# Softmax denominators inverted once per head, spread over partitions, and broadcast back through a DRAM scratch in the attention tail

A Trainium2 kernel in raw Bass, reviewed for correctness before it was run.

## The reference

~~~python
import numpy as np
import jax
import jax.numpy as jnp
def _softmax(x, axis=-1):
    return jax.nn.softmax(x, axis=axis)
def _gelu(x):
    return jax.nn.gelu(x, approximate=True)
def _silu(x):
    return jax.nn.silu(x)
def _sigmoid(x):
    return jax.nn.sigmoid(x)
def _layernorm(x, axis=-1, eps=1e-05):
    m = jnp.mean(x, axis=axis, keepdims=True)
    v = jnp.var(x, axis=axis, keepdims=True)
    return (x - m) / jnp.sqrt(v + eps)
def _scatter_add(tgt, idx, src, axis=0):
    return tgt.at[idx].add(src)
def _segment_sum(src, seg, n):
    return jax.ops.segment_sum(src, seg, n)
kernel_name = 'mk_prb_d1_jaxref_r4_e6b66f'
def setup_inputs(seed: int=0):
    np.random.seed(seed)
    _w = jnp.asarray
    def _L0_attn_setup():
        import jax, jax.numpy as jnp
        import numpy as np
        N_HEAD = 16
        R = 8
        THRESHOLD = 0.1
        def _causal_attention(Q, K, V):
            D = Q.shape[-1]
            scores = jnp.einsum('bhqd,bhkd->bhqk', Q, K) / jnp.sqrt(jnp.asarray(D, Q.dtype))
            T = Q.shape[2]
            causal = jnp.tril(jnp.ones((T, T), dtype=bool))
            scores = jnp.where(causal, scores, jnp.asarray(-jnp.inf, scores.dtype))
            probs = jax.nn.softmax(scores, axis=-1)
            return jnp.einsum('bhqk,bhkd->bhqd', probs, V)
        key = jax.random.key(seed)
        k1, k2, k3 = jax.random.split(key, 3)
        B, T, C = (2, 512, 512)
        fused_dim = 3 * C
        x = jax.random.normal(k1, (B, T, C), dtype=jnp.float32)
        W_attn = jax.random.normal(k2, (fused_dim, C), dtype=jnp.float32) * (1.0 / np.sqrt(C))
        W_proj = jax.random.normal(k3, (C, C), dtype=jnp.float32) * (1.0 / np.sqrt(C))
        w_std = jnp.ones((N_HEAD,), dtype=jnp.float32) * 0.5
        w_rec = jnp.ones((N_HEAD,), dtype=jnp.float32) * 0.3
        return {'x': x, 'W_attn': W_attn, 'W_proj': W_proj, 'w_std': w_std, 'w_rec': w_rec}
    _L0_attn_in = _L0_attn_setup()
    def _L0_ffn_setup():
        import jax, jax.numpy as jnp
        import numpy as np
        B, S, H, I = (1, 64, 512, 1536)
        def _quantized_matmul(x, w, scale):
            wq = w.astype(jnp.float8_e4m3fn).astype(x.dtype)
            y = jnp.einsum('bsi,io->bso', x, wq)
            return y * scale
        key = jax.random.key(seed)
        ks = jax.random.split(key, 7)
        return {'x': jax.random.normal(ks[0], (B, S, H), dtype=jnp.float32), 'gate_w': jax.random.normal(ks[1], (H, I), dtype=jnp.float32) * 0.02, 'up_w': jax.random.normal(ks[2], (H, I), dtype=jnp.float32) * 0.02, 'down_w': jax.random.normal(ks[3], (I, H), dtype=jnp.float32) * 0.02, 'gate_scale': jax.random.uniform(ks[4], (I,), dtype=jnp.float32, minval=0.5, maxval=1.5), 'up_scale': jax.random.uniform(ks[5], (I,), dtype=jnp.float32, minval=0.5, maxval=1.5), 'down_scale': jax.random.uniform(ks[6], (H,), dtype=jnp.float32, minval=0.5, maxval=1.5)}
    _L0_ffn_in = _L0_ffn_setup()
    _d = {'L0_attn_x': _L0_attn_in['x'], 'L0_attn_W_attn': _L0_attn_in['W_attn'], 'L0_attn_W_proj': _L0_attn_in['W_proj'], 'L0_attn_w_std': _L0_attn_in['w_std'], 'L0_attn_w_rec': _L0_attn_in['w_rec'], 'L0_ffn_gate_w': _L0_ffn_in['gate_w'], 'L0_ffn_up_w': _L0_ffn_in['up_w'], 'L0_ffn_down_w': _L0_ffn_in['down_w'], 'L0_ffn_gate_scale': _L0_ffn_in['gate_scale'], 'L0_ffn_up_scale': _L0_ffn_in['up_scale'], 'L0_ffn_down_scale': _L0_ffn_in['down_scale']}
    _x0 = _d['L0_attn_x']
    _d['L0_attn_x'] = jax.random.normal(jax.random.fold_in(jax.random.key(seed), 1), (1, 4096, 512), dtype=_x0.dtype)
    del _x0
    return _d
def reference(L0_attn_x, L0_attn_W_attn, L0_attn_W_proj, L0_attn_w_std, L0_attn_w_rec, L0_ffn_gate_w, L0_ffn_up_w, L0_ffn_down_w, L0_ffn_gate_scale, L0_ffn_up_scale, L0_ffn_down_scale):
    def _L0_attn_ref(x, W_attn, W_proj, w_std, w_rec):
        import jax, jax.numpy as jnp
        import numpy as np
        N_HEAD = 16
        R = 8
        THRESHOLD = 0.1
        def _causal_attention(Q, K, V):
            D = Q.shape[-1]
            scores = jnp.einsum('bhqd,bhkd->bhqk', Q, K) / jnp.sqrt(jnp.asarray(D, Q.dtype))
            T = Q.shape[2]
            causal = jnp.tril(jnp.ones((T, T), dtype=bool))
            scores = jnp.where(causal, scores, jnp.asarray(-jnp.inf, scores.dtype))
            probs = jax.nn.softmax(scores, axis=-1)
            return jnp.einsum('bhqk,bhkd->bhqd', probs, V)
        B, T, C = x.shape
        H = N_HEAD
        head_dim = C // H
        D_std = head_dim - R
        q_std_end = H * D_std
        k_std_end = q_std_end + H * D_std
        v_end = k_std_end + C
        q_low_end = v_end + H * R
        fused = jnp.einsum('btc,fc->btf', x, W_attn)
        def split_heads(a, d):
            return a.reshape(B, T, H, d).transpose(0, 2, 1, 3)
        Q_std = split_heads(fused[..., :q_std_end], D_std)
        K_std = split_heads(fused[..., q_std_end:k_std_end], D_std)
        V = split_heads(fused[..., k_std_end:v_end], head_dim)
        Q_low = split_heads(fused[..., v_end:q_low_end], R)
        K_low = split_heads(fused[..., q_low_end:], R)
        use_ra = (w_rec > THRESHOLD).reshape(1, H, 1, 1)
        ws = jnp.sqrt(jnp.clip(w_std, 1e-08, None)).reshape(1, H, 1, 1)
        wr = jnp.sqrt(jnp.clip(w_rec, 1e-08, None)).reshape(1, H, 1, 1)
        Qf_low = jnp.where(use_ra, wr * K_low, ws * Q_low)
        Kf_low = jnp.where(use_ra, wr * Q_low, ws * K_low)
        Qf = jnp.concatenate([ws * Q_std, Qf_low], axis=-1)
        Kf = jnp.concatenate([ws * K_std, Kf_low], axis=-1)
        out = _causal_attention(Qf, Kf, V)
        out = out.transpose(0, 2, 1, 3).reshape(B, T, C)
        return jnp.einsum('btc,oc->bto', out, W_proj)
    def _L0_ffn_ref(x, gate_w, up_w, down_w, gate_scale, up_scale, down_scale):
        import jax, jax.numpy as jnp
        import numpy as np
        B, S, H, I = (1, 64, 512, 1536)
        def _quantized_matmul(x, w, scale):
            wq = w.astype(jnp.float8_e4m3fn).astype(x.dtype)
            y = jnp.einsum('bsi,io->bso', x, wq)
            return y * scale
        gate = jax.nn.silu(_quantized_matmul(x, gate_w, gate_scale))
        up = _quantized_matmul(x, up_w, up_scale)
        fuse = gate * up
        return _quantized_matmul(fuse, down_w, down_scale)
    x = L0_attn_x
    xn = _layernorm(x, axis=-1)
    x = x + _L0_attn_ref(xn, L0_attn_W_attn, L0_attn_W_proj, L0_attn_w_std, L0_attn_w_rec) + _L0_ffn_ref(xn, L0_ffn_gate_w, L0_ffn_up_w, L0_ffn_down_w, L0_ffn_gate_scale, L0_ffn_up_scale, L0_ffn_down_scale)
    return x
_drawn_inputs = setup_inputs
def setup_inputs(seed=0):
    import zlib
    import numpy as np
    out = dict(_drawn_inputs(seed))
    spreads = {'L0_attn_w_std': (0.5, 0.2), 'L0_attn_w_rec': (0.30000001192092896, 0.6)}
    factors = {}
    for name, (base, spread) in spreads.items():
        noise = np.random.default_rng([zlib.crc32(name.encode()), seed]).standard_normal(out[name].shape)
        drawn = base * np.exp(spread * noise) if base else spread * noise
        out[name] = jnp.asarray(drawn.astype(out[name].dtype))
    for name, factor in factors.items():
        out[name] = (out[name] * factor).astype(out[name].dtype)
    return out
~~~

## The kernel before

This version passed the check below.

Parts that the change does not touch are left out, as marked.

~~~python
import math
import concourse.bass as bass
from concourse import mybir
from contextlib import ExitStack
F32 = mybir.dt.float32
F16 = mybir.dt.float16
BF16 = mybir.dt.bfloat16
F8 = mybir.dt.float8e4
ALU = mybir.AluOpType
ACT = mybir.ActivationFunctionType
AX = mybir.AxisListType
P = 128
T = 4096
C = 512
H = 16
D = C // H
R = 8
DS = D - R
I = 1536
CC = C // P
IT = I // P
QT = 512
NT = T // QT
TB = QT // P
NB = T // P
ROWS = 3 * D
THRESHOLD = 0.1
EPS = 1e-5
MASKED = -1e30
LIFT = 18 * math.log(2.0) * math.sqrt(D)
EXP_SCALE = 1.0 / math.sqrt(D)
XN_SCALE = 256.0
W_TOP = 4096.0
FUSE_TOP = 32768.0
FP8_SLACK = 1.0625
NQK = 2 * CC
NACC = NQK + 2 * TB
NPRE = 3 * CC
PAIR_PARTS = ((0, 0), (0, 1), (1, 0))
def token_phase(nc, a, keep, scratch):
    with ExitStack() as ctx:
        sem = lambda name: ctx.enter_context(nc.semaphore(name))
        sb = lambda name, shape, dt: ctx.enter_context(nc.sbuf_tensor(name, shape, dt))
# ... lines 44 to 79 left out
        ps = [ctx.enter_context(nc.psum_tensor(f"tok_ps{n}", [P, QT], F32)) for n in range(8)]
# ... lines 81 to 142 left out
        def _(sp):
# ... lines 144 to 156 left out
            with sp.Fori(0, NT) as t:
                for n in range(NQK):
                    sp.wait_ge(qk_low, t * NQK + (n + 1))
                    for part in (0, 1):
                        sp.dma_start(scratch["qk"][n // CC, part, (n % CC) * P:(n % CC + 1) * P,
                                                   bass.ds(t * QT, QT)],
                                     qk_part[:, n % 2, part, :]).then_inc(qk_saved[n % 2], 16)
                for b in range(TB):
                    sp.wait_ge(v_low, t * TB + (b + 1))
# ... lines 166 to 168 left out
                    if b % 2 == 1:
                        sp.wait_ge(kd_ready, t * CC + (b + 1))
                        for part in (0, 1):
                            sp.dma_start(scratch["kd"][part, b // 2 * 2 * P:(b // 2 + 1) * 2 * P,
                                                       bass.ds(t * (QT // 2), QT // 2)]
                                         .rearrange("(c p) t -> p c t", p=P),
                                         kd_part[:, part, :, :]).then_inc(kd_saved, 16)
            sp.wait_ge(kd_saved, NT * 64)
            for k in (0, 1):
                sp.wait_ge(qk_saved[k], (NT * (NQK // 2) + 1) * 32)
                sp.wait_ge(v_saved[k], (NT * (TB // 2) + 1) * 16)
        @block.gpsimd
        def _(pool):
            for name in ("ident", "ident16", "mask_kq", "mask_qk"):
                nc.gpsimd.memset(keep[name][:, :], 0.0).then_inc(const_zero, 1)
            pool.wait_ge(const_zero, 4)
            for name in ("ident", "ident16"):
                m = keep[name][:, :]
# ... lines 187 to 193 left out
            nc.gpsimd.memset(v_parts[:, :, :, 3, :], 1.0).then_inc(const_done, 1)
            pool.wait_ge(peak_ready, 1)
            nc.gpsimd.partition_all_reduce(peak[:, 1, 0:3], peak[:, 0, 0:3], P,
                                           bass.bass_isa.ReduceOp.max).then_inc(peak_all, 1)
            def block_differences(t, c, first=False):
# ... lines 199 to 201 left out
                by_pair = lambda x: x.rearrange("p (j q) -> p j q", q=P)
                pool.wait_ge(qk_low, t * NQK + (n + 1))
                if not (first and c == 0):
                    pool.wait_ge(kd_ready, m)
                wide, high = by_pair(kd_wide[:, :]), by_pair(kd_part[:, 0, c % 2, :])
                nc.gpsimd.tensor_tensor(wide, even[:, 0, :, :], odd[:, 0, :, :], ALU.subtract)\
                    .then_inc(kd_step, 1)
                pool.wait_ge(kd_step, t * (4 * CC) + (4 * c + 1))
                nc.gpsimd.tensor_tensor(wide, wide, even[:, 1, :, :], ALU.add).then_inc(kd_step, 1)
                pool.wait_ge(kd_step, t * (4 * CC) + (4 * c + 2))
                if c % 2 == 0 and not (first and c == 0):
                    pool.wait_ge(kd_saved, t * 64 + c // 2 * 32)
                nc.gpsimd.tensor_tensor(high, wide, odd[:, 1, :, :], ALU.subtract).then_inc(kd_step, 1)
                pool.wait_ge(kd_step, t * (4 * CC) + (4 * c + 3))
                nc.gpsimd.tensor_tensor(wide, wide, odd[:, 1, :, :], ALU.subtract).then_inc(kd_step, 1)
                pool.wait_ge(kd_step, t * (4 * CC) + (4 * c + 4))
                nc.gpsimd.tensor_tensor(kd_part[:, 1, c % 2, :], kd_wide[:, :], kd_part[:, 0, c % 2, :],
                                        ALU.subtract).then_inc(kd_ready, 1)
            for n in range(1, NPRE, 2):
                pool.wait_ge(slab_cast, n + 1)
                nc.gpsimd.tensor_copy(slab_target(n), stage8[:, n % 2, :]).then_inc(wide_pool, 1)
                for c in {CC - 1: (0,), CC + 1: (1,), CC + 3: (2, 3)}.get(n, ()):
                    block_differences(0, c, first=True)
                if n == 2 * CC + 1:
                    pool.wait_ge(peak_ready, 2)
                    nc.gpsimd.partition_all_reduce(peak[:, 1, 3:7], peak[:, 0, 3:7], P,
                                                   bass.bass_isa.ReduceOp.max).then_inc(peak_all, 1)
# ... lines 229 to 232 left out
        def _(pe):
# ... lines 234 to 243 left out
            def tile(t, first=False, last=False):
# ... lines 245 to 272 left out
                for i in range(IT):
                    for k in (0, 1):
                        if i >= 2:
                            pe.wait_ge(fuse_ready if k else silu_ready, t * IT + (i - 1))
                        for c in range(CC):
                            for part in (0, 1):
                                mm = nc.tensor.matmul(gu[k][i % 2][:, :],
# ... lines 280 to 282 left out
                                                      stop=(c == CC - 1 and part == 1))
                        mm.then_inc(up_ready if k else gate_ready, 1)
                if first:
                    pe.wait_ge(wide_act, NPRE // 2)
# ... lines 287 to 614 left out
PAIR_WIDTH = 2 * (QT // P)
def max_chunks():
    chunks = []
    for r in range(NB):
# ... lines 619 to 623 left out
        if r % TB == TB - 1:
            chunks.append(([r - 2, r], None, 2, False))
    return chunks
PAIRS = score_pairs()
CHUNKS = max_chunks()
NPAIR = len(PAIRS)
NIT = 2 * NPAIR
NCHUNK = len(CHUNKS)
PAIRED = [c for c in range(NCHUNK) if CHUNKS[c][3]]
NPAIRED = len(PAIRED)
paired_before = lambda c: sum(1 for p in PAIRED if p < c)
HALVES = [(c, diff) for c in range(NCHUNK) for diff in (True, False) if CHUNKS[c][3] or not diff]
HALF_AT = {half: h for h, half in enumerate(HALVES)}
BANKS = 3
MAXIMA = NB // PAIR_WIDTH + 1
FIRST_SLOT = 4
LAST_SLOT = NPAIR - 6
PV_LAG = 2
OUT_LAG = 1
NP_BUF = 6
PACE = 2.3
LOADS = 9 * 16
RING = 2
HALF = H // 2
LAST_IT = HALF - 1
def width_of(n):
    return sum(st[3] for st in PAIRS[n % NPAIR][1])
def chunk_slots():
    blocks_of = lambda chunk: len(chunk[0]) * chunk[2]
    span = [width_of(n) if FIRST_SLOT <= n < LAST_SLOT else 0 for n in range(NPAIR)]
    total, done, slot, slots = sum(blocks_of(c) for c in CHUNKS), 0, FIRST_SLOT, []
    for chunk in CHUNKS:
        while (done + blocks_of(chunk) / 2) * sum(span) >= total * sum(span[:slot + 1]) and slot < LAST_SLOT - 1:
            slot += 1
        slots.append(slot)
        done += blocks_of(chunk)
    return slots
CHUNK_SLOT = chunk_slots()
def chunks_at(slot):
    return [c for c in range(NCHUNK) if CHUNK_SLOT[c] == slot]
def in_last_head(n, last):
    return last and n >= NPAIR
def split_of(n, last=False):
    width = width_of(n)
    if in_last_head(n, last):
        return min(width, 512)
    searched = sum((CHUNKS[c][2] * P // 2 if CHUNKS[c][3] else QT) + 100 for c in chunks_at(n % NPAIR))
    split = int((searched + width) / (1 + PACE)) // 32 * 32
    return width if width - split < 64 else split
def dve_before(n, last=False):
    return sum(1 for m in range(n) if width_of(m) > split_of(m, last))
NDVE = dve_before(NIT)
def tile_end(i):
    return (i + 1) * (i + 2) - 1
def tile_due(i):
    return tile_end(i) + 9 if i >= 0 else 0
def unit_slot(u):
    i, c = divmod(u, CC)
    return tile_due(i - 1) + (c + 1) * (tile_due(i) - tile_due(i - 1)) // CC
NUNIT = NT * CC
units_in = lambda slot: [u for u in range(NUNIT) if unit_slot(u) == slot]
pieces_in = lambda slot: [(i, slot - tile_due(i) - 3) for i in range(NT) if 0 <= slot - tile_due(i) - 3 < TB]
TAIL = tile_due(NT - 1) + 3 + TB + 1
def attention_phase(nc, a, keep, scratch, out):
    with ExitStack() as ctx:
        sem = lambda name: ctx.enter_context(nc.semaphore(name))
        sb = lambda name, shape, dt: ctx.enter_context(nc.sbuf_tensor(name, shape, dt))
        q_sb = [sb(f"q_sb{k}", [P, T], F16) for k in (0, 1)]
        k_sb = [sb(f"k_sb{k}", [P, T], F16) for k in (0, 1)]
        v_sb = [sb(f"v_sb{k}", [P, NB, P], BF16) for k in (0, 1)]
        probs = sb("probs", [P, NP_BUF, 2 * QT], F32)
        probs_low = sb("probs_low", [P, NP_BUF, 2 * QT], F16)
        out_sb = sb("out_sb", [P, 2, QT], F32)
        kd_sb = [sb(f"kd_sb{k}", [P, T // 2], F16) for k in (0, 1)]
        ticket = sb("ticket", [1, 4], F32)
        row_max = sb("row_max", [P, NB, MAXIMA], F32)
        excess = sb("excess", [P, 2, QT], F32)
        head_max = sb("head_max", [P, NB], F32)
        shift = sb("shift", [NB, P], F16)
        w_raw = probs[:, :, :].rearrange("p b q -> p (b q)")[:, 0:CC * C]
        w_proj = sb("w_proj_sb", [P, 2, CC, C], F16)
        w_peak = sb("w_peak", [P, 2], F32)
        w_factor = sb("w_factor", [P, 3], F32)
        parts = sb("parts", [P, RING, 4, QT], F32)
        attn = excess
        attn_part = sb("attn_part", [P, 2, 2, CC, QT], F16)
        scores = [ctx.enter_context(nc.psum_tensor(f"scores{n}", [P, QT], F32)) for n in range(BANKS)]
        search = [ctx.enter_context(nc.psum_tensor(f"search{n}", [P, QT], F32)) for n in range(BANKS)]
        out_ps = [ctx.enter_context(nc.psum_tensor(f"out_ps{n}", [P, QT], F32)) for n in (0, 1)]
        probs_high = probs[:, :, :].rearrange("p b q -> p (b q)").bitcast(BF16)\
            .rearrange("p (b q two) -> p b q two", b=NP_BUF, two=2)
        filled = sem("filled")
        qk_loaded = [sem("qk_loaded0"), sem("qk_loaded1")]
        v_loaded = [sem("v_loaded0"), sem("v_loaded1")]
        shift_loaded = [sem("shift_loaded0"), sem("shift_loaded1")]
        scores_ready = sem("scores_ready")
        exp_done = sem("exp_done")
        low_pool = sem("low_pool")
        low_dve = sem("low_dve")
        pv_done = sem("pv_done")
        out_copied = sem("out_copied")
        out_saved = [sem("out_saved0"), sem("out_saved1")]
        diff_ready = sem("diff_ready")
        search_ready = sem("search_ready")
        excess_ready = sem("excess_ready")
        search_used = sem("search_used")
        max_ready = sem("max_ready")
        max_turned = sem("max_turned")
        shift_ready = sem("shift_ready")
        w_in = sem("w_in")
        peak_ready = sem("peak_ready")
        peak_all = sem("peak_all")
        w_step = sem("w_step")
        w_high = sem("w_high")
        w_split = sem("w_split")
        parts_in = [sem(f"parts_in{k}") for k in range(RING)]
        parts_added = sem("parts_added")
        out_step = sem("out_step")
        attn_ready = sem("attn_ready")
        attn_high = sem("attn_high")
        attn_low = sem("attn_low")
        proj_ready = sem("proj_ready")
        y_ready = sem("y_ready")
        y_saved = sem("y_saved")
        block = ctx.enter_context(nc.Block())
        def bank_of(base, c, diff):
            banks = search + scores if base is first else search
            return banks[HALF_AT[c, diff] % len(banks)]
        def wait_bank(pe, base, c, diff):
            before = HALF_AT[c, diff] - (2 * BANKS if base is first else BANKS)
            if before >= 0:
                last, was_diff = HALVES[before]
                if was_diff:
                    pe.wait_ge(excess_ready, base["paired"] + (paired_before(last) + 1))
                else:
                    pe.wait_ge(search_used, base["chunk"] + (last + 1))
        def pe_search_diff(pe, base, b, c):
            (r,), j, blocks, _ = CHUNKS[c]
            if c == 0:
                pe.wait_ge(qk_loaded[b], base["loads"][b])
                if base is not first:
                    pe.wait_ge(shift_ready, base["head"])
            wait_bank(pe, base, c, True)
# ... lines 767 to 770 left out
        def pe_search(pe, base, b, c):
            rows, j, blocks, paired = CHUNKS[c]
            bank = bank_of(base, c, False)
            wait_bank(pe, base, c, False)
            if paired:
                (r,), width = rows, blocks * P // 2
                odd = k_sb[b][0:ROWS, j * P:(j + blocks) * P]\
                    .rearrange("p (j two q) -> p j two q", two=2, q=P)[:, :, 1, :]
                mm = nc.tensor.matmul(bank[:, 0:width].rearrange("p (j q) -> p j q", q=P),
                                      q_sb[b][0:ROWS, r * P:(r + 1) * P], odd, start=True, stop=True)
            else:
                width = blocks * P
                for x, r in enumerate(rows):
                    nc.tensor.matmul(bank[:, x * width:(x + 1) * width], q_sb[b][0:ROWS, r * P:(r + 1) * P],
                                     k_sb[b][0:ROWS, (r + 1) * P - width:(r + 1) * P], start=True, stop=False)
# ... lines 786 to 788 left out
        def act_search(act, base, c):
            width, n = CHUNKS[c][2] * P // 2, paired_before(c)
            act.wait_ge(diff_ready, base["paired"] + (n + 1))
            if n >= 2:
                act.wait_ge(search_used, base["chunk"] + (PAIRED[n - 2] + 1))
            elif base is not first:
                act.wait_ge(search_used, base["chunk"] - (NCHUNK - PAIRED[n - 2] - 1))
            nc.scalar.activation(excess[:, n % 2, 0:width], bank_of(base, c, True)[:, 0:width], ACT.Relu)\
                .then_inc(excess_ready, 1)
        def dve_search(dve, base, c):
            rows, j, blocks, paired = CHUNKS[c]
            bank = bank_of(base, c, False)
            dve.wait_ge(search_ready, base["chunk"] + (c + 1))
# ... lines 802 to 828 left out
        def sp_load(sp, head, b):
            rows = bass.ds(head * D, D)
            for at, part in ((0, 0), (1, 0), (2, 1)):
                sp.dma_start(q_sb[b][at * D:(at + 1) * D, :], scratch["qk"][0, part, rows, :])\
                    .then_inc(qk_loaded[b], 16)
            for at, part in ((0, 0), (1, 1), (2, 0)):
                sp.dma_start(k_sb[b][at * D:(at + 1) * D, :], scratch["qk"][1, part, rows, :])\
                    .then_inc(qk_loaded[b], 16)
                sp.dma_start(kd_sb[b][at * D:(at + 1) * D, :], scratch["kd"][part, rows, :])\
                    .then_inc(qk_loaded[b], 16)
        def sp_load_v(sp, head, b):
            sp.dma_start(v_sb[b][:, :, :], scratch["v"].rearrange("(n p) h m -> p n h m", p=P)
                         [:, :, bass.ds(head, 1), :].rearrange("p n h m -> p n (h m)"))\
                .then_inc(v_loaded[b], 16)
        def search_base(it, s):
            b = 1 - s
            return {"chunk": it * (2 * NCHUNK) + (s + 1) * NCHUNK,
                    "paired": (it * 2 + (s + 1)) * NPAIRED, "head": it * 2 + (s + 1),
                    "loads": {b: it * LOADS + (1 if s == 0 else 2) * LOADS},
                    "shifts": {s: it * 16 + 16}}
        first = {"chunk": 0, "paired": 0, "head": 0, "loads": {0: LOADS}, "shifts": {1: 0}}
        @block.gpsimd
        def _(pool):
            for b in (0, 1):
                nc.gpsimd.memset(k_sb[b][ROWS:ROWS + 1, :], 1.0).then_inc(filled, 1)
                pool.wait_ge(filled, b + 1)
            nc.gpsimd.memset(row_max[:, :, :], MASKED).then_inc(filled, 1)
            pool.wait_ge(peak_ready, 1)
            nc.gpsimd.partition_all_reduce(w_peak[:, 1:2], w_peak[:, 0:1], P,
                                           bass.bass_isa.ReduceOp.max).then_inc(peak_all, 1)
            def low_part(it, n, last=False):
                steps = 1 if split_of(n, last) <= PAIRS[n % NPAIR][1][0][3] else 2
                pool.wait_ge(exp_done, it * (2 * NIT) + (2 * n + steps))
                pool.wait_ge(pv_done, it * NIT + (n + 1))
                width = split_of(n, last)
                nc.gpsimd.tensor_tensor(probs_low[:, n % NP_BUF, 0:width], probs[:, n % NP_BUF, 0:width],
                                        probs_high[:, n % NP_BUF, 0:width, 1], ALU.subtract)\
                    .then_inc(low_pool, 1)
            with pool.Fori(0, LAST_IT) as it:
                for n in range(NIT):
                    low_part(it, n)
            for n in range(NPAIR):
                low_part(LAST_IT, n, last=True)
            for slot in range(TAIL):
                if slot < NPAIR:
                    low_part(LAST_IT, NPAIR + slot, last=True)
                for u in units_in(slot + 1):
                    pool.wait_ge(parts_in[u % RING], 16 * (u // RING + 1))
                    nc.gpsimd.tensor_tensor(parts[:, u % RING, 0, :], parts[:, u % RING, 0, :],
                                            parts[:, u % RING, 1, :], ALU.add).then_inc(parts_added, 1)
        @block.tensor
        def _(pe):
            pe.sem_inc(pv_done, NP_BUF)
            pe.wait_ge(filled, 3)
            for c in range(NCHUNK):
                if CHUNKS[c][3]:
                    pe_search_diff(pe, first, 0, c)
                pe_search(pe, first, 0, c)
            pe_turn(pe, first)
            def score_step(it, n, x):
                head, k = divmod(n, NPAIR)
                s, m = head % 2, 2 * n + x
                if k == 0 and x == 0:
                    pe.wait_ge(shift_loaded[s], it * 16 + (head // 2 + 1) * 16)
                if m >= BANKS:
                    pe.wait_ge(exp_done, it * (2 * NIT) + (m + 1 - BANKS))
                i, steps = PAIRS[k]
                j, q0, _, width, diag = steps[x]
                bank = scores[m % BANKS]
                mm = nc.tensor.matmul(bank[:, 0:width], k_sb[s][0:ROWS + 1, j * P:(j + 1) * P],
                                      q_sb[s][0:ROWS + 1, i * QT + q0:(i + 1) * QT],
                                      start=True, stop=not diag)
                if diag:
                    mm = nc.tensor.matmul(bank[:, 0:P], keep["ident16"][:, :],
                                          keep["mask_kq"][:, :], start=False, stop=True)
                mm.then_inc(scores_ready, 1)
            def product_step(it, n, x, last=False):
# ... lines 906 to 910 left out
                if x == 0:
# ... lines 912 to 916 left out
                    if width_of(n) > split_of(n, last):
                        pe.wait_ge(low_dve, it * NDVE + (dve_before(n, last) + 1))
                for part in (0, 1):
                    rhs = (probs_high[:, n % NP_BUF, col:col + width, 1] if part == 0
                           else probs_low[:, n % NP_BUF, col:col + width])
                    mm = nc.tensor.matmul(out_ps[tile % 2][:, q0:QT], v_sb[s][:, j, :], rhs,
                                          start=(j == 0 and part == 0),
                                          stop=(j == TB * (i + 1) - 1 and part == 1))
                if x == len(steps) - 1:
                    mm.then_inc(pv_done, 1)
            def slot(it, n, last=False):
                head, k = divmod(n, NPAIR)
                base = search_base(it, head) if head < 2 and not (last and head == 1) else None
                work = chunks_at(k) if base else []
                halves = [half for half in HALVES if half[0] in work]
                cuts = [0] + [(len(halves) * x + 2) // 3 for x in (1, 2, 3)]
                for x in (0, 1, 2):
                    if x < 2 and (n + 1 < NIT or not last):
                        score_step(it, n + 1, x)
                    for c, diff in halves[cuts[x]:cuts[x + 1]]:
# ... lines 937 to 950 left out
            for n in range(NPAIR, NPAIR + TAIL):
# ... lines 952 to 956 left out
                for i, b in pieces_in(n - NPAIR):
# ... lines 958 to 964 left out
                    for c in range(CC):
                        for p, (ap, wp) in enumerate(PAIR_PARTS):
                            mm = nc.tensor.matmul(search[m % 2][:, :],
                                                  attn_part[:, i % 2, ap, c, b * P:(b + 1) * P],
                                                  w_proj[:, wp, c, :], start=(c == 0 and p == 0),
                                                  stop=(c == CC - 1 and p == 2))
                    mm.then_inc(proj_ready, 1)
        @block.vector
        def _(dve):
# ... lines 974 to 979 left out
            dve.wait_ge(w_step, 1)
            nc.vector.reciprocal(w_factor[:, 0:1], w_factor[:, 1:2]).then_inc(w_step, 1)
            nc.vector.tensor_tensor(w_factor[:, 2:3], w_factor[:, 1:2], keep["v_scale"][:, 1:2], ALU.mult)\
                .then_inc(w_step, 1)
# ... lines 984 to 994 left out
                .then_inc(shift_ready, 1)
            def slot(it, n, last=False):
                head, k = divmod(n, NPAIR)
                base = None if last and head == 1 else search_base(it, head)
                work = list(chunks_at(k)) if base else []
                total, split = width_of(n), split_of(n, last)
                if total > split:
                    dve.wait_ge(exp_done, it * (2 * NIT) + (2 * n + 2))
                    dve.wait_ge(pv_done, it * NIT + (n + 1))
                    nc.vector.tensor_tensor(probs_low[:, n % NP_BUF, split:total],
                                            probs[:, n % NP_BUF, split:total],
                                            probs_high[:, n % NP_BUF, split:total, 1],
                                            ALU.subtract).then_inc(low_dve, 1)
                for c in work:
                    dve_search(dve, base, c)
                if base and k == LAST_SLOT - 1:
                    dve_max(dve, base)
                if base and k == LAST_SLOT + 1:
                    dve_shift(dve, base, 1 - head)
            def normalise(u):
                part = parts[:, u % RING, :, :]
                dve.wait_ge(parts_in[u % RING], 16 * (u // RING + 1))
                nc.vector.reciprocal(part[:, 3, :], part[:, 3, :]).then_inc(out_step, 1)
                dve.wait_ge(parts_added, u + 1)
                nc.vector.tensor_tensor(part[:, 0, :], part[:, 0, :], part[:, 2, :], ALU.add)\
                    .then_inc(out_step, 1)
                dve.wait_ge(out_step, 2 * u + 2)
                if u >= 2:
                    dve.wait_ge(attn_low, u - 1)
                nc.vector.scalar_tensor_tensor(out=attn[:, u % 2, :], in0=part[:, 0, :],
                                               scalar=keep["v_scale"][:, 0:1], in1=part[:, 3, :],
                                               op0=ALU.mult, op1=ALU.mult).then_inc(attn_ready, 1)
            def normalised_low(u):
                i, c = divmod(u, CC)
                dve.wait_ge(attn_high, u + 1)
                nc.vector.tensor_tensor(attn_part[:, i % 2, 1, c, :], attn[:, u % 2, :],
                                        attn_part[:, i % 2, 0, c, :], ALU.subtract)\
                    .then_inc(attn_low, 1)
            with dve.Fori(0, LAST_IT) as it:
                for n in range(NIT):
                    slot(it, n)
            for n in range(NPAIR):
                slot(LAST_IT, n, last=True)
            for k in range(TAIL):
                if k < NPAIR:
                    slot(LAST_IT, NPAIR + k, last=True)
                for u in units_in(k - 2):
                    normalised_low(u)
                for u in units_in(k):
                    normalise(u)
                for i, b in pieces_in(k - 1):
                    m = i * TB + b
                    dve.wait_ge(proj_ready, m + 1)
                    nc.vector.scalar_tensor_tensor(out=keep["x"][:, m, :], in0=search[m % 2][:, :],
                                                   scalar=w_factor[:, 2:3], in1=keep["x"][:, m, :],
                                                   op0=ALU.mult, op1=ALU.add).then_inc(y_ready, 1)
        @block.scalar
        def _(act):
            act.sem_inc(out_copied, 2)
            def exp_step(it, n, x):
                _, _, col, width, _ = PAIRS[n % NPAIR][1][x]
                m = 2 * n + x
                act.wait_ge(scores_ready, it * (2 * NIT) + (m + 1))
                if x == 0:
                    act.wait_ge(pv_done, it * NIT + (n + 1))
                nc.scalar.activation(probs[:, n % NP_BUF, col:col + width], scores[m % BANKS][:, 0:width],
                                     ACT.Exp, scale=EXP_SCALE).then_inc(exp_done, 1)
            def copy_output(it, n):
                head, k = divmod(n, NPAIR)
                i = PAIRS[k][0]
                if k < NPAIR - 1 and PAIRS[k + 1][0] == i:
                    return
                tile = head * NT + i
                act.wait_ge(pv_done, it * NIT + (n + 1 + NP_BUF))
                act.wait_ge(out_saved[tile % 2], it * (NT * 16) + (tile // 2 + 1) * 16)
                nc.scalar.activation(out_sb[:, tile % 2, :], out_ps[tile % 2][:, :], ACT.Copy)\
                    .then_inc(out_copied, 1)
# ... lines 1072 to 1079 left out
            LAG = PV_LAG + OUT_LAG
# ... lines 1081 to 1083 left out
            def slot(it, n):
                head, k = divmod(n - 1, NPAIR)
                work = [c for c in chunks_at(k) if CHUNKS[c][3]] if head < 2 else []
                base = {"chunk": it * (2 * NCHUNK) + (head + 1) * NCHUNK,
                        "paired": (it * 2 + (head + 1)) * NPAIRED} if work else None
                for x, some in enumerate((work[:1], work[1:])):
                    exp_step(it, n, x)
                    if x == 1:
                        copy_output(it, n - LAG)
                    for c in some:
                        act_search(act, base, c)
            with act.Fori(0, LAST_IT) as it:
                for n in range(LAG, NIT + LAG):
                    slot(it, n)
            for n in range(LAG, NPAIR):
                slot(LAST_IT, n)
            for n in range(NPAIR, NPAIR + TAIL):
                if n < NIT:
                    for x in (0, 1):
                        exp_step(LAST_IT, n, x)
                if n < NIT + LAG:
                    copy_output(LAST_IT, n - LAG)
                for u in units_in(n - NPAIR - 2):
                    i, c = divmod(u, CC)
                    act.wait_ge(attn_ready, u + 1)
                    if i >= 2 and c == 0:
                        act.wait_ge(proj_ready, TB * (i - 1))
                    nc.scalar.activation(attn_part[:, i % 2, 0, c, :], attn[:, u % 2, :], ACT.Copy)\
                        .then_inc(attn_high, 1)
        @block.sync
        def _(sp):
            for b in (0, 1):
                sp.sem_inc(out_saved[b], 16)
            for b in (0, 1):
                sp_load(sp, b, b)
                sp_load_v(sp, b, b)
            sp_shift(sp, first, 0)
            def store_output(it, s, i):
                tile = s * NT + i
                sp.wait_ge(out_copied, it * (2 * NT) + (tile + 1 + 2))
                sp.dma_start(scratch["out"][:, bass.ds(it * (2 * D) + s * D, D), i * QT:(i + 1) * QT],
                             out_sb[:, tile % 2, :]).then_inc(out_saved[tile % 2], 16)
            def head(it, s, load):
                for i in range(NT):
                    if i == NT - 1:
                        sp_shift(sp, search_base(it, s), 1 - s)
                        if load:
                            sp.wait_ge(scores_ready, it * (2 * NIT) + (s + 1) * (2 * NPAIR))
                            sp_load(sp, it * 2 + (s + 2), s)
                    store_output(it, s, i)
                if load:
                    sp.wait_ge(pv_done, it * NIT + ((s + 1) * NPAIR + NP_BUF))
                    sp_load_v(sp, it * 2 + (s + 2), s)
            def store_y(i):
                sp.wait_ge(y_ready, (i + 1) * TB)
                sp.dma_start(out[i * QT:(i + 1) * QT, :].rearrange("(b p) c -> p b c", p=P),
                             keep["x"][:, i * TB:(i + 1) * TB, :]).then_inc(y_saved, 16)
            with sp.Fori(0, LAST_IT) as it:
                for s in (0, 1):
                    head(it, s, load=True)
            head(LAST_IT, 0, load=False)
            for i in range(NT):
                for c in range(CC):
                    u = i * CC + c
                    if c == CC - 1:
                        store_output(LAST_IT, 1, i)
                        if i >= 2:
                            store_y(i - 2)
                        sp.wait_ge(out_saved[i % 2], ((HALF * 2 - 1) * (NT // 2) + i // 2 + 2) * 16)
                    elif i == 0 and c == 0:
                        for b in (0, 1):
                            sp.wait_ge(out_saved[b], ((HALF * 2 - 1) * (NT // 2) + 1) * 16)
                    if u >= RING:
                        sp.wait_ge(attn_ready, u - RING + 1)
                    sp.dma_start(parts[:, u % RING, :, :],
                                 scratch["out"][:, c * P:(c + 1) * P, i * QT:(i + 1) * QT]
                                 .rearrange("k r q -> r k q")).then_inc(parts_in[u % RING], 16)
            store_y(NT - 2)
            store_y(NT - 1)
            sp.wait_ge(y_saved, 16 * NT)
def build(nc, a, out):
    scratch = {
        "qk": nc.dram_tensor("qk_scratch", (2, 2, C, T), F16).ap(),
        "kd": nc.dram_tensor("kd_scratch", (2, C, T // 2), F16).ap(),
        "v": nc.dram_tensor("v_scratch", (T, H, P), BF16).ap(),
        "out": nc.dram_tensor("out_scratch", (4, C, T), F32).ap(),
    }
    with ExitStack() as ctx:
        sb = lambda c, name, shape, dt: c.enter_context(nc.sbuf_tensor(name, shape, dt))
        keep = {
            "x": sb(ctx, "x_sb", [P, NB, C], F32),
            "ident": sb(ctx, "ident", [P, P], F32),
            "ident16": sb(ctx, "ident16", [P, P], BF16),
            "mask_kq": sb(ctx, "mask_kq", [P, P], BF16),
            "mask_qk": sb(ctx, "mask_qk", [P, P], BF16),
            "v_scale": sb(ctx, "v_scale", [P, 2], F32),
        }
        token_phase(nc, a, keep, scratch)
        attention_phase(nc, a, keep, scratch, out)
def kernel(**inputs):
    import numpy as _np
    import concourse.bacc as _bacc
    from concourse import mybir as _mybir
    from concourse.bass_utils import run_bass_kernel_spmd as _run
    arr = {n: _np.asarray(v) for n, v in inputs.items()}
    w = arr["L0_attn_W_attn"]
    q_std, k_std, v, q_low, k_low = _np.split(w, [H * DS, 2 * H * DS, 2 * H * DS + C, 2 * H * DS + C + H * R])
    by_head = lambda std, low: _np.concatenate(
        [std.reshape(H, DS, C), low.reshape(H, R, C)], axis=1).reshape(C, C).T
    by_feature = lambda w: (_np.repeat(w, D) if w.size == H else w).reshape(CC, P).T
    is_low = (_np.arange(C) % D >= DS).astype(_np.float32)
    data = {
# ... lines 1196 to 1210 left out
    args = {n: nc.dram_tensor(f"in_{n}", v.shape, _mybir.dt.from_np(v.dtype), kind="ExternalInput").ap()
            for n, v in data.items()}
    out = nc.dram_tensor("out", (T, C), F32, kind="ExternalOutput").ap()
    build(nc, args, out)
    r = _run(nc, [{f"in_{n}": v for n, v in data.items()}], core_ids=[0])
    return r.results[0]["out"].reshape(1, T, C)
~~~

## The change

The output scratch holds each head's softmax sum 32 times over, and the tail took a reciprocal of a full [128, 512] slice of it for every unit. This version inverts each sum only once. The first 14 heads are gathered into 112 partitions and inverted while head 14 runs, and the last two heads are done tile by tile in a small buffer spread over 64 partitions. The inverses go to a new DRAM scratch and are broadcast into `parts[:, slot, 3, :]` by a second load, and the tail schedule is moved later to make room for the round trip.

~~~diff
--- before.py
+++ after.py
@@ -672,12 +672,19 @@
     return width if width - split < 64 else split
 def dve_before(n, last=False):
     return sum(1 for m in range(n) if width_of(m) > split_of(m, last))
 NDVE = dve_before(NIT)
+EARLY = H - 2
+SPREAD = P // H
+LATE_SPREAD = 32
+EARLY_TILE = 4
+DUE = 12
 def tile_end(i):
     return (i + 1) * (i + 2) - 1
 def tile_due(i):
-    return tile_end(i) + 9 if i >= 0 else 0
+    return tile_end(i) + DUE if i >= 0 else 0
+def inverse_slot(i):
+    return tile_end(i) + DUE - 5
 def unit_slot(u):
     i, c = divmod(u, CC)
     return tile_due(i - 1) + (c + 1) * (tile_due(i) - tile_due(i - 1)) // CC
 NUNIT = NT * CC
@@ -701,11 +708,13 @@
         head_max = sb("head_max", [P, NB], F32)
         shift = sb("shift", [NB, P], F16)
         w_raw = probs[:, :, :].rearrange("p b q -> p (b q)")[:, 0:CC * C]
         w_proj = sb("w_proj_sb", [P, 2, CC, C], F16)
+        late_sums = sb("late_sums", [P, 2, QT // LATE_SPREAD], F32)
         w_peak = sb("w_peak", [P, 2], F32)
         w_factor = sb("w_factor", [P, 3], F32)
         parts = sb("parts", [P, RING, 4, QT], F32)
+        early_sums = parts[0:EARLY * SPREAD, 0, 0, :]
         attn = excess
         attn_part = sb("attn_part", [P, 2, 2, CC, QT], F16)
         scores = [ctx.enter_context(nc.psum_tensor(f"scores{n}", [P, QT], F32)) for n in range(BANKS)]
         search = [ctx.enter_context(nc.psum_tensor(f"search{n}", [P, QT], F32)) for n in range(BANKS)]
@@ -736,8 +745,11 @@
         w_step = sem("w_step")
         w_high = sem("w_high")
         w_split = sem("w_split")
         parts_in = [sem(f"parts_in{k}") for k in range(RING)]
+        sums_in = sem("sums_in")
+        sums_inverted = sem("sums_inverted")
+        inverse_saved = sem("inverse_saved")
         parts_added = sem("parts_added")
         out_step = sem("out_step")
         attn_ready = sem("attn_ready")
         attn_high = sem("attn_high")
@@ -872,9 +884,9 @@
             for slot in range(TAIL):
                 if slot < NPAIR:
                     low_part(LAST_IT, NPAIR + slot, last=True)
                 for u in units_in(slot + 1):
-                    pool.wait_ge(parts_in[u % RING], 16 * (u // RING + 1))
+                    pool.wait_ge(parts_in[u % RING], 32 * (u // RING + 1))
                     nc.gpsimd.tensor_tensor(parts[:, u % RING, 0, :], parts[:, u % RING, 0, :],
                                             parts[:, u % RING, 1, :], ALU.add).then_inc(parts_added, 1)
         @block.tensor
         def _(pe):
@@ -1012,14 +1024,12 @@
                 if base and k == LAST_SLOT + 1:
                     dve_shift(dve, base, 1 - head)
             def normalise(u):
                 part = parts[:, u % RING, :, :]
-                dve.wait_ge(parts_in[u % RING], 16 * (u // RING + 1))
-                nc.vector.reciprocal(part[:, 3, :], part[:, 3, :]).then_inc(out_step, 1)
                 dve.wait_ge(parts_added, u + 1)
                 nc.vector.tensor_tensor(part[:, 0, :], part[:, 0, :], part[:, 2, :], ALU.add)\
                     .then_inc(out_step, 1)
-                dve.wait_ge(out_step, 2 * u + 2)
+                dve.wait_ge(out_step, u + 1)
                 if u >= 2:
                     dve.wait_ge(attn_low, u - 1)
                 nc.vector.scalar_tensor_tensor(out=attn[:, u % 2, :], in0=part[:, 0, :],
                                                scalar=keep["v_scale"][:, 0:1], in1=part[:, 3, :],
@@ -1034,11 +1044,19 @@
                 for n in range(NIT):
                     slot(it, n)
             for n in range(NPAIR):
                 slot(LAST_IT, n, last=True)
+                if n == tile_end(EARLY_TILE):
+                    dve.wait_ge(sums_in, 16)
+                    nc.vector.reciprocal(early_sums, early_sums).then_inc(sums_inverted, 1)
             for k in range(TAIL):
                 if k < NPAIR:
                     slot(LAST_IT, NPAIR + k, last=True)
+                for i in range(NT):
+                    if inverse_slot(i) == k:
+                        late = late_sums[0:2 * LATE_SPREAD, i % 2, :]
+                        dve.wait_ge(sums_in, 16 * (i + 2))
+                        nc.vector.reciprocal(late, late).then_inc(sums_inverted, 1)
                 for u in units_in(k - 2):
                     normalised_low(u)
                 for u in units_in(k):
                     normalise(u)
@@ -1124,8 +1142,18 @@
                 sp.dma_start(scratch["out"][:, bass.ds(it * (2 * D) + s * D, D), i * QT:(i + 1) * QT],
                              out_sb[:, tile % 2, :]).then_inc(out_saved[tile % 2], 16)
             def head(it, s, load):
                 for i in range(NT):
+                    if not load and i == EARLY_TILE - 2:
+                        for b in (0, 1):
+                            sp.wait_ge(out_saved[b], (LAST_IT * NT + 1) * 16)
+                        sp.dma_start(early_sums, scratch["out"][3, 0:EARLY * D, :]
+                                     .rearrange("(h d) (s q) -> h d s q", d=D, s=SPREAD)[:, 0, :, :])\
+                            .then_inc(sums_in, 16)
+                    if not load and i == EARLY_TILE + 1:
+                        sp.wait_ge(sums_inverted, 1)
+                        sp.dma_start(scratch["inverse"][0:EARLY, :].rearrange("h (s q) -> h s q", s=SPREAD),
+                                     early_sums).then_inc(inverse_saved, 16)
                     if i == NT - 1:
                         sp_shift(sp, search_base(it, s), 1 - s)
                         if load:
                             sp.wait_ge(scores_ready, it * (2 * NIT) + (s + 1) * (2 * NPAIR))
@@ -1149,16 +1177,32 @@
                         store_output(LAST_IT, 1, i)
                         if i >= 2:
                             store_y(i - 2)
                         sp.wait_ge(out_saved[i % 2], ((HALF * 2 - 1) * (NT // 2) + i // 2 + 2) * 16)
+                        if i == 0:
+                            sp.wait_ge(out_saved[1], ((HALF * 2 - 1) * (NT // 2) + 1) * 16)
+                        late = late_sums[0:2 * LATE_SPREAD, i % 2, :]
+                        spread = lambda rows: rows.rearrange("h (s q) -> h s q", s=LATE_SPREAD)
+                        sp.dma_start(late, spread(scratch["out"][3, EARLY * D:C, i * QT:(i + 1) * QT]
+                                                  .rearrange("(h d) q -> h d q", d=D)[:, 0, :]))\
+                            .then_inc(sums_in, 16)
+                        sp.wait_ge(sums_inverted, i + 2)
+                        sp.dma_start(spread(scratch["inverse"][EARLY:H, i * QT:(i + 1) * QT]), late)\
+                            .then_inc(inverse_saved, 16)
+                        sp.wait_ge(inverse_saved, 16 * (i + 2))
                     elif i == 0 and c == 0:
                         for b in (0, 1):
                             sp.wait_ge(out_saved[b], ((HALF * 2 - 1) * (NT // 2) + 1) * 16)
+                        sp.wait_ge(inverse_saved, 16)
                     if u >= RING:
                         sp.wait_ge(attn_ready, u - RING + 1)
-                    sp.dma_start(parts[:, u % RING, :, :],
-                                 scratch["out"][:, c * P:(c + 1) * P, i * QT:(i + 1) * QT]
+                    sp.dma_start(parts[:, u % RING, 0:3, :],
+                                 scratch["out"][0:3, c * P:(c + 1) * P, i * QT:(i + 1) * QT]
                                  .rearrange("k r q -> r k q")).then_inc(parts_in[u % RING], 16)
+                    heads = P // D
+                    sp.dma_start(parts[:, u % RING, 3, :],
+                                 scratch["inverse"][c * heads:(c + 1) * heads, i * QT:(i + 1) * QT]
+                                 .unsqueeze(1).broadcast_to([heads, D, QT])).then_inc(parts_in[u % RING], 16)
             store_y(NT - 2)
             store_y(NT - 1)
             sp.wait_ge(y_saved, 16 * NT)
 def build(nc, a, out):
@@ -1166,8 +1210,9 @@
         "qk": nc.dram_tensor("qk_scratch", (2, 2, C, T), F16).ap(),
         "kd": nc.dram_tensor("kd_scratch", (2, C, T // 2), F16).ap(),
         "v": nc.dram_tensor("v_scratch", (T, H, P), BF16).ap(),
         "out": nc.dram_tensor("out_scratch", (4, C, T), F32).ap(),
+        "inverse": nc.dram_tensor("inverse_scratch", (H, T), F32).ap(),
     }
     with ExitStack() as ctx:
         sb = lambda c, name, shape, dt: c.enter_context(nc.sbuf_tensor(name, shape, dt))
         keep = {
~~~

## The check

The check is the build for the chip, then a run in the instruction-level simulator with its race detector on. The run must end, and the outputs must be finite and agree with the reference within bounds. The ways it can end:

A. it passes
B. a data race: two accesses to the same memory (SBUF, PSUM or DRAM) that nothing orders, a PSUM bank conflict among them
C. a semaphore race: a wait that different increments can meet, or an increment or clear that is not ordered with a wait and can change what the wait sees
D. deadlock or hang: instructions wait on each other for ever, whether the build finds the cycle, the simulator stops, or the run times out
E. NaN or inf turns up in an output or on the way
F. wrong values: finite, but they differ from the reference by more than the check allows
G. a read of memory that was never written or still holds another tile's data, or an access out of bounds
H. the build refuses the kernel: no space, an operand or instruction that the hardware rules do not allow, or a check of the builder such as low-precision accumulation
I. the chip stops the program with an error

## The review, before the run

**Early sums (heads 0–13).** SP waits `out_saved[b]` for (7·8+1)·16 = 57·16, which is the initial 16 plus 56 stores per parity. ScalarE waited for the same value before it copied tile 0 or 1 of the last trip, so newer stores cannot stand in for older ones. `early_sums` is [112, 512] and the source is 14×8×512, so the element counts agree. DVE inverts after slot 29. The gather needs only tiles 0 and 1 of head 14, so there is no cycle here. SP stores the inverse before tile 5.

**Alias of `early_sums` with `parts` slot 0.** The first load into that slot follows `sp.wait_ge(inverse_saved, 16)`. Safe.

**`parts_in`.** Two DMAs give 32 per unit, and Pool waits `32 * (u // RING + 1)`. DVE no longer waits on the loads itself but is ordered through `parts_added`. Reuse of a slot is held by `attn_ready`. Safe.

**`out_step`.** One increment per unit against `u + 1`. Correct.

**Late buffer.** Slot `i % 2` is rewritten two tiles later, after `inverse_saved` has been waited for. The counts `16 * (i + 2)` and `i + 2` include the early step. Correct.

**Layout.** Partition p of unit c belongs to head 4c + p//32, which matches the broadcast of four rows by 32. Heads 14 and 15 fall only in c = 3, after the late store. Correct.

**Space and operands.** The visible SBUF tensors come to about 206.3 KiB per partition, and `late_sums` adds 128 bytes, below the roughly 208 KiB the Trainium skill's SBUF page gives as usable. The new DMAs pair a 2-D SBUF side with a 3-D DRAM side of equal size. That leaves a small doubt about the builder.

**Order of DVE and SP in the tail: least trust.** With `DUE = 12`, `tile_due` is 13, 17, 23, 31, … for tiles 0, 1, 2, 3. The slots of `normalise` are then:
- units 0–3: 3, 6, 9, 13
- units 4–7: 14, 15, 16, 17
- units 8–11: 18, 20, 21, 23

`inverse_slot(i)` is `tile_end(i) + 7`, which gives 8, 12, 18, 26, ….

At the inverse slot DVE blocks on `dve.wait_ge(sums_in, 16 * (i + 2))`. SP issues that gather only at c = 3 of tile i, after the loads of c = 0, 1 and 2 in its own program order. Each of those loads, from u = 2 on, stands behind `sp.wait_ge(attn_ready, u - RING + 1)` with `RING = 2`. To reach c = 3, SP must have passed u = 4i + 2, which needs `attn_ready` ≥ 4i + 1. So `normalise(4i)` must come before DVE's inverse step for tile i.

- Tile 0: unit 0 is at slot 3, before slot 8. Good.
- Tile 1: at k = 12 DVE has run `normalise` for units 0, 1 and 2, so `attn_ready` = 3. `sums_in` is 32 (early plus tile 0), and DVE waits for 48. SP passes u = 4, which needs 3, and stops at u = 5, which needs 4. The fourth increment is `normalise(3)` at k = 13, behind the blocked wait. Even past that, u = 6 needs 5, from slot 14.

DVE therefore waits for an SP DMA that SP cannot reach until DVE moves on. Only SP raises `sums_in` and only `normalise` raises `attn_ready`. Both streams are in order, so timing cannot break the cycle.

Tile 2 has the same fault: its inverse is at slot 18, ahead of `normalise(8)` in the same slot. From tile 3 on (26 against 25) the order works. The offset of 5 slots suits the long tiles, but the early tiles' four units are packed too tightly for a ring of two.

The cure is to issue the late gather before the tile's ring-gated loads, or to place the inverse after `normalise(4i)`.

**Numerics.** The reciprocals are of the same values as before, so no change is expected.

Chances: A 3%, B 2%, C 1%, D 88%, E 0%, F 1%, G 1%, H 4%, I 0%.

Forecast: D

## The result

The version deadlocked.

~~~text
DeadlockException: Deadlock detected!
simulate(): machine quiescent with 20 timeline(s) still parked — deadlock:
  core 0 I-10298: parked on DeviceAcquire { device: Engine { engine: PE, component: WAIT_STAGE }, role: OTHER, parts: DeviceParts { mask: 65535, mode: 0 } }
  core 0 I-10298: parked on SemWait { wait: SyncWait { sync_type: semaphore, id: 165, ant_name: Some("low_dve"), wait_mode: sem_ge_imm, wait_value: Some(1091), wait_reg: None }, receive_overhead_ns: 29 }
  core 0 I-10299: parked on DeviceAcquire { device: Engine { engine: PE, component: WAIT_STAGE }, role: OTHER, parts: DeviceParts { mask: 65535, mode: 0 } }
  core 0 I-10301: parked on DeviceAcquire { device: Engine { engine: PE, component: WAIT_STAGE }, role: OTHER, parts: DeviceParts { mask: 65535, mode: 0 } }
  core 0 I-10302: parked on DeviceAcquire { device: Engine { engine: PE, component: WAIT_STAGE }, role: OTHER, parts: DeviceParts { mask: 65535, mode: 0 } }
  core 0 I-10303: parked on DeviceAcquire { device: Engine { engine: PE, component: WAIT_STAGE }, role: OTHER, parts: DeviceParts { mask: 65535, mode: 0 } }
  core 0 I-10305: parked on DeviceAcquire { device: Engine { engine: PE, component: WAIT_STAGE }, role: OTHER, parts: DeviceParts { mask: 65535, mode: 0 } }
  core 0 I-10307: parked on DeviceAcquire { device: Engine { engine: PE, component: WAIT_STAGE }, role: OTHER, parts: DeviceParts { mask: 65535, mode: 0 } }
  core 0 I-14524: parked on SemWait { wait: SyncWait { sync_type: semaphore, id: 185, ant_name: Some("sums_in"), wait_mode: sem_ge_imm, wait_value: Some(48), wait_reg: None }, receive_overhead_ns: 7 }
  core 0 I-14526: parked on DeviceAcquire { device: Engine { engine: DVE, component: WAIT_STAGE }, role: OTHER, parts: DeviceParts { mask: 65535, mode: 0 } }
  core 0 I-18566: parked on SemWait { wait: SyncWait { sync_type: semaphore, id: 190, ant_name: Some("attn_ready"), wait_mode: sem_ge_imm, wait_value: Some(4), wait_reg: None }, receive_overhead_ns: 8 }
  core 0 I-18568: parked on DeviceAcquire { device: Engine { engine: Activation, component: WAIT_STAGE }, role: OTHER, parts: DeviceParts { mask: 65535, mode: 0 } }
  core 0 I-19245: parked on SemWait { wait: SyncWait { sync_type: semaphore, id: 190, ant_name: Some("attn_ready"), wait_mode: sem_ge_imm, wait_value: Some(4), wait_reg: None }, receive_overhead_ns: 0 }
  core 0 I-4631: parked on SemWait { wait: SyncWait { sync_type: semaphore, id: 184, ant_name: Some("parts_in1"), wait_mode: sem_ge_imm, wait_value: Some(96), wait_reg: None }, receive_overhead_ns: 35 }
[cut]
~~~

## The repair

A later version passed the same check. Against the failing version:

~~~diff
--- before.py
+++ after.py
@@ -677,19 +677,19 @@
 SPREAD = P // H
 LATE_SPREAD = 32
 EARLY_TILE = 4
 DUE = 12
 def tile_end(i):
     return (i + 1) * (i + 2) - 1
 def tile_due(i):
     return tile_end(i) + DUE if i >= 0 else 0
 def inverse_slot(i):
-    return tile_end(i) + DUE - 5
+    return max(tile_end(i) + DUE - 5, tile_due(i - 1) + 1)
 def unit_slot(u):
     i, c = divmod(u, CC)
     return tile_due(i - 1) + (c + 1) * (tile_due(i) - tile_due(i - 1)) // CC
 NUNIT = NT * CC
 units_in = lambda slot: [u for u in range(NUNIT) if unit_slot(u) == slot]
 pieces_in = lambda slot: [(i, slot - tile_due(i) - 3) for i in range(NT) if 0 <= slot - tile_due(i) - 3 < TB]
 TAIL = tile_due(NT - 1) + 3 + TB + 1
 def attention_phase(nc, a, keep, scratch, out):
     with ExitStack() as ctx:
@@ -1167,47 +1167,48 @@
                 sp.dma_start(out[i * QT:(i + 1) * QT, :].rearrange("(b p) c -> p b c", p=P),
                              keep["x"][:, i * TB:(i + 1) * TB, :]).then_inc(y_saved, 16)
             with sp.Fori(0, LAST_IT) as it:
                 for s in (0, 1):
                     head(it, s, load=True)
             head(LAST_IT, 0, load=False)
             for i in range(NT):
                 for c in range(CC):
                     u = i * CC + c
-                    if c == CC - 1:
+                    if c == CC - 2:
                         store_output(LAST_IT, 1, i)
-                        if i >= 2:
-                            store_y(i - 2)
                         sp.wait_ge(out_saved[i % 2], ((HALF * 2 - 1) * (NT // 2) + i // 2 + 2) * 16)
                         if i == 0:
                             sp.wait_ge(out_saved[1], ((HALF * 2 - 1) * (NT // 2) + 1) * 16)
                         late = late_sums[0:2 * LATE_SPREAD, i % 2, :]
                         spread = lambda rows: rows.rearrange("h (s q) -> h s q", s=LATE_SPREAD)
                         sp.dma_start(late, spread(scratch["out"][3, EARLY * D:C, i * QT:(i + 1) * QT]
                                                   .rearrange("(h d) q -> h d q", d=D)[:, 0, :]))\
                             .then_inc(sums_in, 16)
                         sp.wait_ge(sums_inverted, i + 2)
                         sp.dma_start(spread(scratch["inverse"][EARLY:H, i * QT:(i + 1) * QT]), late)\
                             .then_inc(inverse_saved, 16)
+                    elif c == CC - 1:
                         sp.wait_ge(inverse_saved, 16 * (i + 2))
                     elif i == 0 and c == 0:
                         for b in (0, 1):
                             sp.wait_ge(out_saved[b], ((HALF * 2 - 1) * (NT // 2) + 1) * 16)
                         sp.wait_ge(inverse_saved, 16)
                     if u >= RING:
                         sp.wait_ge(attn_ready, u - RING + 1)
                     sp.dma_start(parts[:, u % RING, 0:3, :],
                                  scratch["out"][0:3, c * P:(c + 1) * P, i * QT:(i + 1) * QT]
                                  .rearrange("k r q -> r k q")).then_inc(parts_in[u % RING], 16)
                     heads = P // D
                     sp.dma_start(parts[:, u % RING, 3, :],
                                  scratch["inverse"][c * heads:(c + 1) * heads, i * QT:(i + 1) * QT]
                                  .unsqueeze(1).broadcast_to([heads, D, QT])).then_inc(parts_in[u % RING], 16)
+                if i >= 2:
+                    store_y(i - 2)
             store_y(NT - 2)
             store_y(NT - 1)
             sp.wait_ge(y_saved, 16 * NT)
 def build(nc, a, out):
     scratch = {
         "qk": nc.dram_tensor("qk_scratch", (2, 2, C, T), F16).ap(),
         "kd": nc.dram_tensor("kd_scratch", (2, C, T // 2), F16).ap(),
         "v": nc.dram_tensor("v_scratch", (T, H, P), BF16).ap(),
         "out": nc.dram_tensor("out_scratch", (4, C, T), F32).ap(),
~~~

## Which parts matter

Each of these was run through the same check:

- the repair without its part at lines 1191 to 1191 (from `sp.wait_ge(inverse_saved, 16 * (i + 2))`) of the failing version: passed the check
- only the part of the repair at lines 1191 to 1191 (from `sp.wait_ge(inverse_saved, 16 * (i + 2))`) of the failing version: failed with a data race ("RaceCondition: Single-core race (core 0) / READ(inverse_scratch) without proper synchronization with prior op WRITE(inverse_scratch) that updates inverse_saved to 32, but this READ only waited on inverse_saved >= 16. Both are SDMA packets (numbered per (queue, engine) ring, over the whole run, in the order their producers registered them): prior is packets on HWDGE queue of SP (qSPDynamicHW) engines 0,1 (#509 on engine 0); current is packets on HWDGE queue of SP (qSPDynamicHW) engines 0,1,2,3 (#511 on engine 0): the two DMAs spray these bytes over their ")
- the repair without its part at lines 1176 to 1179 (from `if c == CC - 1:`) of the failing version: failed with a data race ("RaceCondition: Single-core race (core 0) / READ(inverse_scratch) without proper synchronization with prior op WRITE(inverse_scratch) that updates inverse_saved to 32, but this READ only waited on inverse_saved >= 16. Both are SDMA packets (numbered per (queue, engine) ring, over the whole run, in the order their producers registered them): prior is packets on HWDGE queue of SP (qSPDynamicHW) engines 0,1 (#509 on engine 0); current is packets on HWDGE queue of SP (qSPDynamicHW) engines 0,1,2,3 (#511 on engine 0): the two DMAs spray these bytes over their ")
- only the part of the repair at lines 686 to 686 (from `return tile_end(i) + DUE - 5`) of the failing version: deadlocked, as before
- only the part of the repair at lines 1176 to 1179 (from `if c == CC - 1:`) of the failing version: deadlocked, as before
- only the part of the repair at lines 1205 to 1205 (from `store_y(NT - 2)`) of the failing version: deadlocked, as before

## Why

**The lines.** In the tail DVE runs, per trip k, after the last head's `slot` work, the inverse step, then `normalised_low`, then `normalise(u)`, then the pieces that raise `y_ready`. The inverse step stands at `return tile_end(i) + DUE - 5` and waits `dve.wait_ge(sums_in, 16 * (i + 2))`. SP raises that semaphore with the late gather under `if c == CC - 1:`. That gather comes after the tile's loads for c = 0, 1 and 2, each from u = 2 on behind `sp.wait_ge(attn_ready, u - RING + 1)`. Only `normalise` raises `attn_ready`.

**Code order, tile 1.** `tile_due` is 13, 17, 23 for tiles 0, 1, 2. `normalise` runs units 0 to 3 at k = 3, 6, 9, 13 and units 4 to 7 at k = 14 to 17. The inverse of tile 0 is at k = 8, that of tile 1 at k = 12.
- DVE: `normalise(2)` at k = 9, inverse wait for tile 1 at k = 12, `normalise(3)` at k = 13.
- SP: load u = 4 (needs 3), load u = 5 (needs 4), load u = 6 (needs 5), then the tile 1 gather.

**The cycle.** At k = 12 `attn_ready` is 3. DVE holds the fourth increment behind its wait for `sums_in` 48. SP holds the increment to 48 behind its wait for `attn_ready` 4. The tool prints both: `sums_in` with wait_value 48 and `attn_ready` with wait_value 4. The other wait on 4 fits ScalarE's `act.wait_ge(attn_ready, u + 1)` for u = 3. `parts_in1` at 96 is Pool waiting for unit 5's loads, 32 · 3, which SP has not issued. The PE wait on `low_dve` fits an increment from a later DVE slot.

**A second cycle, tile 2.** `store_y(i - 2)` also stands before the gather. For i = 2 it needs `y_ready` 4, which DVE reaches at k = 20, while the inverse is at k = 18. The run never got that far. This is counted, not run.

**The repair.** It has three parts that matter, and it cures the order instead of hiding it.
- The gather moves to `if c == CC - 2:`. SP then needs `attn_ready` only up to 4i, that is `normalise(4i - 1)`, at slot `tile_due(i - 1)`.
- `max(tile_end(i) + DUE - 5, tile_due(i - 1) + 1)` puts the inverse at least one slot after that. Only tile 1 changes, from 12 to 14; tile 2 stays at 18 and `normalise(7)` is at 17.
- `store_y(i - 2)` no longer stands before the gather, which opens the tile 2 cycle; the diff puts it at the end of the tile.

**Runs of parts.** Line 686 alone still deadlocked: SP needs `attn_ready` 5 to reach c = 3, and `normalise(4)` stands after the inverse inside k = 14. Lines 1176 to 1179 alone still deadlocked: tile 1's inverse is at 12, ahead of `normalise(3)` at 13. That mutant also loses six `store_y` calls, so `sp.wait_ge(y_saved, 16 * NT)` could not be met either, and the run does not isolate line 686. The part at 1205 alone deadlocked.

The repair without the new `elif c == CC - 1:` passed. That line only delays the wait on `inverse_saved` to c = 3 and has nothing to do with the fault. In the two runs that raced, the `elif` repeats the `if` condition, so the wait is never issued and the read of tile 0's inverse is unguarded. Those races come from the mutants.

**Not settled.** No run leaves out only line 686 or only the move of `store_y`. That line 686 is needed, and that `store_y(i - 2)` must not stand before the gather, rests on the counts above. By the same counts `store_y` could have stayed at c = 3, behind the moved gather.

## On a chip

It would hang on a chip too: the cycle is made of semaphore waits in two in-order instruction streams, so no timing opens it. The Trainium skill's page on debugging hangs names an unsatisfiable set of semaphore waits as a cause of kernel hangs, which end in a timeout; no chip run is shown.

## The review in hindsight

The review was right, on the fault and on the place. The deciding step was to list the slots of `normalise` beside those of `inverse_slot` and set them against SP's order: "at k = 12 DVE has run `normalise` for units 0, 1 and 2, so `attn_ready` = 3". It gave the 48 and the 4 that the tool later printed.

A real flaw: for tile 2 it named only `normalise(8)` and did not count `store_y(i - 2)`, which also stands before the gather in SP's order. `pieces_in(k - 1)` gives the fourth `y_ready` at k = 20, and the inverse is at 18. For that reason its second cure, placing "the inverse after `normalise(4i)`", would leave tile 2 blocked unless the inverse went past k = 20 or `store_y` moved (counted, not run). Its first cure does not say where `store_y` would stand.

## What to carry to other kernels

When a change adds a round trip between two in-order streams, write both streams in code order, with a slot number for each wait and each increment, and do it for the shortest trips: an offset that suits long tiles failed here at tile 1. Count every wait that stands before the DMA in the issuing queue, ring waits and output stores included. When a wait is moved into another branch, check that the branch can be reached: the two mutants with a repeated condition lost the wait and raced.
